# A change to a kernel

A Trainium2 kernel in raw Bass. Each change is traced through the code before it is run; then its result is given, and at the end why.

## The inputs

From the reference program:

~~~python
kernel_name = 'mk_gnn_resnorm_d4_gnn_r64_7b1b7d'
~~~

The reference program's inputs, by name, type and shape:

~~~text
x: float32 [50000, 128]
src: int32 [12500]
dst: int32 [12500]
edge_attr_128: float32 [12500, 128]
edge_weight: float32 [12500]
L0_gnn_W_conv: float32 [128, 128]
L0_gnn_b_conv: float32 [128]
L0_gnn_W_aggr: float32 [256, 128]
L0_gnn_b_aggr: float32 [128]
L1_gnn_weight: float32 [128, 128]
L1_gnn_bias: float32 [128]
L2_gnn_u: float32 [1, 128]
L2_gnn_W1: float32 [256, 128]
L2_gnn_b1: float32 [128]
L2_gnn_g1: float32 [128]
L2_gnn_be1: float32 [128]
L2_gnn_W2: float32 [256, 128]
L2_gnn_b2: float32 [128]
L2_gnn_g2: float32 [128]
L2_gnn_be2: float32 [128]
L3_gnn_W: float32 [128, 128]
L3_gnn_b: float32 [128]
~~~

## The kernel

This version passes the check below. Parts that the changes do not touch are left out, as marked.

~~~python
import numpy as np
import concourse.bass as bass
from concourse import mybir
from contextlib import ExitStack
P = 128
D = 128
G = 7
NODES, EDGES = 50000, 12500
NT = 392
NG = NT // G
NPAD = P * NT
ET = 98
# ... lines 13 to 15 left out
CW = 132
# ... lines 17 to 22 left out
class Step:
    def __init__(self, sem, lead=0, base=0):
        self.sem, self.lead, self.base = sem, lead, base
    def done(self, q):
        return q + (1 + self.lead + self.base)
    def prev(self, q):
        return q + (self.lead + self.base)
    def prev2(self, q):
        return q + (self.lead + self.base - 1)
class Mark:
    def __init__(self, sem, at):
        self.sem, self.at = sem, at
# ... lines 35 to 37 left out
    def __init__(self, sem, per, base=0):
        self.sem, self.per, self.base = sem, per, base
    def at(self, q, j):
        return q * self.per + (self.base * self.per + j)
    def done(self, q):
        return self.at(q, self.per)
    def prev(self, q):
        return self.at(q, 0)
def build(nc, x, xT, edge_attr, dst1, src, weight, W_conv_T, b_conv, W_aggr, b_aggr, W_l1, b_l1,
# ... lines 47 to 52 left out
    with ctx:
# ... lines 54 to 57 left out
        def step(name, lead=0):
            return Step(sem(name), lead)
        def dram(name, shape, dt=f32):
            return nc.dram_tensor(name, shape, dt, kind="Internal").ap()
        def scratch(i):
            return WK[:, i, :].rearrange("p (k f) -> p k f", k=G)
# ... lines 64 to 72 left out
        WK = sb("WK", [P, 12, G * D])
        XM = sb("XM", [P, G, CW])
# ... lines 75 to 97 left out
        MASK = sb("MASK", [P, NT])
# ... lines 99 to 104 left out
        SS1, SD1, R1, SS2, SD2, R2, RM, SS3, SD3, R3, NDD, EM, CS, RW = (small[:, n, :] for n in range(14))
# ... lines 106 to 122 left out
        KP, KS = WK[:, 3, 256:256 + ET], WK[:, 3, 384:384 + ET]
        RR = RCD[:, :]
        LK = WK[:, 6, 0:2 * ET].rearrange("p (t c) -> p t c", c=2)
        ones_t = WK[:, 6, 2 * ET:2 * ET + NT]
        rt = WK[0:1, 6, 0:6 * D].rearrange("a (r f) -> a r f", r=6)
        rest = WK[0:1, 6, 5 * D:6 * D]
        parts = WK[0:1, 2, 512:512 + 3 * D // 2].bitcast(bf16).rearrange("a (r f) -> a r f", r=3)
        GM, GP = WK[:, 7, 0:D + 1], WK[:, 7, 256:256 + D]
        iota_i = WK[:, 5, 0:NT].bitcast(i32)
        iota_h = WK[:, 5, NT:NT + NT // 2].bitcast(f16)
        OHP = WK[:, 10, :].bitcast(f16)[:, 0:4 * P].rearrange("p (a b c) -> p a b c", a=2, b=2)
        OHT = WK[:, 11, :].bitcast(f16)[:, 0:4 * NT].rearrange("p (a b c) -> p a b c", a=2, b=2)
        deg = WK[:, 7, 0:NT]; degout = WK[:, 8, 0:NT]
        cum = WK[:, 7, NT:2 * NT]; posn = WK[:, 8, NT:2 * NT]
        tabs = WK[:, 9, 0:2 * NT].rearrange("p (t c) -> p t c", c=2)
        tri = WK[:, 6, 0:P]
        carried = sem("waits_carried")
        consts = sem("constants_made")
        s_keys, s_wts, s_w32 = sem("keys_loaded"), sem("weights_loaded"), sem("previous_keys_loaded")
        vlink, glink = sem("vector_link"), sem("gpsimd_link")
        def marks(name, n):
            s_ = sem(name)
            return [Mark(s_, m + 1) for m in range(n)]
        (zeros, keys_f, idx_ready, comp_ready, lk_diag, cmask0, hist_out, rowtot, tab_ready, ns_in, ns_ready,
         bn_v1, bn_t1, bn_done1, gr, gr_p, bn_v2, bn_t2, bn_done2) = marks("vector_events", 19)
        (comp_mm, keys_T, lk_mm, rowoff, bn_b1, gr_mm, gr_q, bn_b2) = marks("tensor_events", 8)
        (ns_sq, bn_a1, bn_a2) = marks("scalar_events", 3)
        (cmask, mask1) = marks("gpsimd_events", 2)
        oh, ohmm = step("onehots_built"), step("onehots_counted", 1)
        zgroup = sem("zero_group_stored")
        tab_stored = sem("lookup_stored")
        rk_l, eq_built = [sem("rowkeys0"), sem("rowkeys1")], step("eq_built", 1)
        p1 = {k: step("p1_" + k, 1 if k in ("mm", "xm") else 0) for k in
              ("mm", "sq", "sqrt", "r", "s", "sq2", "sqrt2", "r2", "rm", "x2", "xm", "gram")}
        p1_x, p1_st = [sem("nodes_x0"), sem("nodes_x1")], [sem("p1_stored0"), sem("p1_stored1")]
        ag = {k: step("agg_" + k) for k in ("eqf", "m", "mmT", "aT", "mmP", "p", "cnt")}
        ag_st = [sem("agg_stored0"), sem("agg_stored1")]
        bd_l, bd_mm, bd_r, bd_sc = sem("boundary_rows_loaded"), sem("boundary_product"), sem("boundary_rows_ready"), sem("boundary_scattered")
        edge_sems, counted = {}, {}
        def edge_steps(*names):
            out_ = {}
            for k in names:
                if k not in edge_sems:
                    edge_sems[k], counted[k] = sem("edges_" + k), 0
                out_[k] = Step(edge_sems[k], 1 if k in ("raw", "y", "s", "eaT", "T", "z") else 0, counted[k])
                counted[k] += EG
            return out_
        xs = edge_steps("ix", "T", "aT", "mm", "raw", "ys")
        lk = edge_steps("ix")
        s1 = edge_steps("ix", "c", "rc", "nd", "y", "sq", "sqrt", "r", "rw", "x1")
        s2 = edge_steps("ix", "a", "a2", "s", "bn", "ag", "sqrt", "r", "x2", "keep", "eaT", "eaTc", "xT", "xTc", "z1", "zc", "sq", "stat", "em")
        d1 = edge_steps("ix", "T", "aT", "mm", "c", "rc", "nd", "y", "sq", "sqrt", "r", "x1", "a", "s", "bn", "ag", "sqrt2", "r2", "x2")
        s4 = edge_steps("ix", "cp", "T", "aT", "mm", "z")
        h1 = edge_steps("v1", "v", "exp", "t", "s1")
        s5 = edge_steps("v1", "v", "exp", "t", "s1", "s", "bn", "ag", "rw")
        d3 = edge_steps("v1", "v", "exp", "t", "s", "bn", "ag", "u", "u2", "bn2", "ag2", "o")
        lk_use = step("lookup_used", 1)
        gathered = [sem("gathered0"), sem("gathered1")]
        s2_ea = [sem("edge_features0"), sem("edge_features1")]
        bn_v, bn_t, bn_done, bn_b, bn_a = (bn_v1, bn_v2), (bn_t1, bn_t2), (bn_done1, bn_done2), (bn_b1, bn_b2), (bn_a1, bn_a2)
        d1_p, d1_st = sem("d1_sums"), sem("d1_stored")
        d2 = {k: step("d2_" + k, 1 if k in ("z", "T") else 0) for k in ("T", "aT", "mm", "z", "sq", "stat", "em")}
        d2_x, d2_p, d2_st = [sem("d2_x0"), sem("d2_x1")], [sem("d2_p0"), sem("d2_p1")], [sem("d2_stored0"), sem("d2_stored1")]
        p2 = {k: step("p2_" + k, 1 if k in ("t", "o") else 0) for k in ("T", "xT", "neg", "exp", "t", "bn", "ag", "u", "sq", "o")}
        for k in ("mm", "s"):
            p2[k] = Step(p1[k].sem, p1[k].lead, NG + 1)
# ... lines 189 to 195 left out
        def wait(eng, st, value):
            eng.wait_ge(st.sem if isinstance(st, (Step, Chain)) else st, value)
        def hold(eng):
            eng.sem_inc(carried, 1)
        def over(t):
            return t.unsqueeze(1).broadcast_to([P, G, D])
        def span(q):
            return bass.ds(q * G, G)
# ... lines 204 to 210 left out
        def _(sp):
# ... lines 212 to 224 left out
            def p1_load(q, u):
                wait(sp, p1["mm"], p1["mm"].prev2(q))
                sp.dma_start(WK[:, u, :], xT[bass.ds(q, 1), :, :].rearrange("a p c -> p (a c)")).then_inc(p1_x[u], 16)
            def p1_store(q, u):
                wait(sp, p1["x2"], p1["x2"].done(q))
                sp.dma_start(x2_dram[bass.ds(q, 1), :, :].rearrange("a p c -> p (a c)"), WK[:, 4 + u, :]).then_inc(p1_st[u], 16)
            def table_view(n, q, width):
                return table[n].rearrange("(t p) w -> p t w", p=P)[:, span(q), 0:width]
# ... lines 233 to 252 left out
            for n in range(4):
                sp.dma_start(x2_dram[NG + n, :, :].rearrange("p (k f) -> p k f", k=G), XM[:, :, 0:D]).then_inc(zgroup, 16)
# ... lines 255 to 258 left out
            def keys_load(q, u):
                wait(sp, eq_built, eq_built.prev2(q))
# ... lines 261 to 286 left out
            with sp.Fori(0, EG // 2) as i:
                for u in (0, 1):
                    q = i * 2 + u
                    wait(sp, s2["eaT"], s2["eaT"].prev2(q))
                    sp.dma_start(scratch(10 + u), edge_attr.rearrange("(t p) f -> p t f", p=P)[:, span(q), :]).then_inc(s2_ea[u], 16)
# ... lines 292 to 294 left out
            wait(sp, p1["gram"], p1["gram"].prev(NG))
            for u in (0, 1):
                sp.wait_ge(p1_x[u], 16 * (NG // 2 + 1))
            def d1_load(q):
                wait(sp, d1["s"], d1["s"].prev(q))
                sp.dma_start(XM[:, :, :], table_view(0, q, CW)).then_inc(d1_p, 16)
                sp.dma_start(scratch(1), table_view(1, q, D)).then_inc(d1_p, 16)
            def loop_f(q, i, u, more):
# ... lines 303 to 305 left out
                wait(sp, d1["x2"], d1["x2"].done(q))
# ... lines 307 to 312 left out
            def d2_load(q, u):
                wait(sp, d2["T"], d2["T"].prev2(q))
                sp.dma_start(WK[:, u, :], xd_dram[bass.ds(q, 1), :, :].rearrange("a p c -> p (a c)")).then_inc(d2_x[u], 16)
                wait(sp, d2["z"], d2["z"].prev2(q))
                sp.dma_start(scratch(3 + u), table_view(2, q, D)).then_inc(d2_p[u], 16)
            def loop_g(q, i, u, more):
                if more:
                    d2_load(q + 1, 1 - u)
                wait(sp, d2["z"], d2["z"].done(q))
# ... lines 322 to 324 left out
            def p2_load(q, u):
                wait(sp, p2["t"], p2["t"].prev2(q))
                sp.dma_start(WK[:, u, :], x2_dram[bass.ds(q, 1), :, :].rearrange("a p c -> p (a c)")).then_inc(p2_x[u], 16)
            def p2_store(q, u):
                wait(sp, p2["o"], p2["o"].done(q))
                sp.dma_start(out.rearrange("(p t) f -> p t f", p=P)[:, span(q), :], GS[:, u, :, 0:D]).then_inc(p2_st[u], 16)
# ... lines 331 to 334 left out
            wait(sp, d2["stat"], d2["stat"].prev(EG))
# ... lines 336 to 339 left out
            wait(sp, p2["t"], p2["t"].done(0))
# ... lines 341 to 373 left out
        def _(pool):
# ... lines 375 to 383 left out
            def gather_group(q, u, ix, index, rows_of, width):
                hold(pool)
                pool.tensor_copy(IX[:, u, :], index[:, span(q)]).then_inc(ix.sem, 1)
# ... lines 387 to 392 left out
            with pool.Fori(0, EG // 2) as i:
                for u in (0, 1):
                    q = i * 2 + u
                    wait(pool, xs["raw"], xs["raw"].prev2(q))
                    wait(pool, xs["T"], xs["T"].prev2(q))
                    gather_group(q, u, xs["ix"], SRCI, x, D)
# ... lines 399 to 402 left out
            pool.affine_select(out=MASK[:, :], in_=MASK[:, :], compare_op=ALU.is_gt, fill=0.0,
                               base=NODES, pattern=[[-1, NT]], channel_multiplier=-NT).then_inc(mask1.sem, 1)
            pool.wait_ge(tab_stored, 16)
            with pool.Fori(0, EG // 2) as i:
                for u in (0, 1):
                    q = i * 2 + u
                    wait(pool, lk_use, lk_use.prev2(q))
# ... lines 410 to 417 left out
            with pool.Fori(0, EG // 2) as i:
                for u in (0, 1):
                    q = i * 2 + u
                    wait(pool, s1["y"], s1["y"].prev2(q))
                    gather_group(q, u, s1["ix"], POSI, table[0], CW)
            scatter_boundary(1, D)
            with pool.Fori(0, EG // 2) as i:
                for u in (0, 1):
                    q = i * 2 + u
                    wait(pool, s2["s"], s2["s"].prev2(q))
                    gather_group(q, u, s2["ix"], POSI, table[1], D)
            wait(pool, s2["s"], s2["s"].prev(EG))
            with pool.Fori(0, EG // 2) as i:
                for u in (0, 1):
                    q = i * 2 + u
                    wait(pool, d1["T"], d1["T"].prev2(q))
                    gather_group(q, u, d1["ix"], DSTI, x, D)
                    bn_done1.passed(pool)
                    wait(pool, h1["s1"], h1["s1"].prev(q))
                    pool.tensor_tensor(scratch(9), Z[:, span(q), :], over(bn1B[:, 0, :]), ALU.mult).then_inc(h1["v1"].sem, 1)
# ... lines 438 to 441 left out
            with pool.Fori(0, EG // 2) as i:
                for u in (0, 1):
                    q = i * 2 + u
                    wait(pool, s4["z"], s4["z"].prev2(q))
                    gather_group(q, u, s4["ix"], POSI, table[2], D)
            def p2_add(q, u):
                wait(pool, p2["exp"], p2["exp"].done(q))
                pool.tensor_tensor(scratch(3), scratch(3), scratch(u), ALU.add).then_inc(p2["t"].sem, 1)
            wait(pool, s4["z"], s4["z"].prev(EG))
            pool.sem_inc(p2["t"].sem, 1)
# ... lines 452 to 454 left out
            with pool.Fori(0, EG // 2) as i:
                for u in (0, 1):
                    q = i * 2 + u
                    wait(pool, s5["s1"], s5["s1"].prev(q))
                    pool.tensor_tensor(scratch(9), Z[:, span(q), :], over(bn2B[:, 0, :]), ALU.mult).then_inc(s5["v1"].sem, 1)
# ... lines 460 to 463 left out
            with pool.Fori(0, EG // 2) as i:
                for u in (0, 1):
# ... lines 466 to 474 left out
                    pool.tensor_tensor(XM[:, :, 0:D], XM[:, :, 0:D], scratch(8), ALU.add).then_inc(d3["u2"].sem, 1)
# ... lines 476 to 484 left out
        def _(pe):
# ... lines 486 to 490 left out
            for st in (ohmm, p1["mm"], s2["eaT"], xs["T"], d2["T"]):
                pe.sem_inc(st.sem, 1)
# ... lines 493 to 506 left out
            with pe.Fori(0, EG // 2) as i:
                for u in (0, 1):
                    q = i * 2 + u
                    wait(pe, gathered[u], i * (16 * G) + (0 * 8 * G * EG + 16 * G))
                    wait(pe, xs["aT"], xs["aT"].prev(q))
                    for k in range(G):
                        last = pe.transpose(pYt[:, k, :], GS[:, u, k, 0:D], ident[:, :])
                    last.then_inc(xs["T"].sem, 1)
# ... lines 515 to 521 left out
                    wait(pe, xs["ys"], xs["ys"].prev(q))
                    wait(pe, xs["aT"], xs["aT"].done(q))
# ... lines 524 to 526 left out
                    last.then_inc(xs["mm"].sem, 1)
# ... lines 528 to 532 left out
            def p1_mm(q, h, u, to=pX, by_turns=False):
                wait(pe, p1_x[u], h * 16 + 16)
                wait(pe, p1["s"], p1["s"].prev2(q) if by_turns else p1["s"].prev(q))
# ... lines 536 to 538 left out
                last.then_inc(p1["mm"].sem, 1)
            def p1_gram(q):
                wait(pe, p1["xm"], p1["xm"].done(q))
                for k in range(G):
                    last = mm(acc[:, 0, 0:D + 1], XM[:, k, 0:D], XM[:, k, 0:D + 1], start=False, stop=False, skip_group_check=True)
                last.then_inc(p1["gram"].sem, 1)
# ... lines 545 to 600 left out
            def loop_e(q, i, u, more):
                wait(pe, s2["eaTc"], s2["eaTc"].done(q))
                wait(pe, s2["x2"], s2["x2"].done(q))
# ... lines 604 to 644 left out
                last.then_inc(d1["mm"].sem, 1)
# ... lines 646 to 657 left out
            def g_transpose(q, h, u):
                wait(pe, d2_x[u], h * 16 + 16)
                wait(pe, d2["z"], d2["z"].prev(q))
                for k in range(G):
                    last = pe.transpose(pXt[:, k, :], scratch(u)[:, k, :], ident[:, :])
                last.then_inc(d2["T"].sem, 1)
                wait(pe, s4["aT"], s4["aT"].prev(q))
                wait(pe, s4["cp"], s4["cp"].done(q))
                for k in range(G):
                    last = pe.transpose(pYt[:, k, :], scratch(M)[:, k, :], ident[:, :])
                last.then_inc(s4["T"].sem, 1)
            def loop_g(q, i, u, more):
                wait(pe, d2["aT"], d2["aT"].done(q))
                for k in range(G):
                    last = mm(pXt[:, k, :], scratch(2)[:, k, :], w2a[:, :], start=True, stop=True)
                last.then_inc(d2["mm"].sem, 1)
                wait(pe, s4["z"], s4["z"].prev(q))
                wait(pe, s4["aT"], s4["aT"].done(q))
                for k in range(G):
                    last = mm(pZt[:, k, :], scratch(WAT)[:, k, :], w2a[:, :], start=True, stop=True)
                last.then_inc(s4["mm"].sem, 1)
                if more:
                    g_transpose(q + 1, i + u, 1 - u)
                wait(pe, d2["em"], d2["em"].done(q))
                wait(pe, d2["sq"], d2["sq"].done(q))
# ... lines 683 to 685 left out
                last.then_inc(d2["stat"].sem, 1)
# ... lines 687 to 696 left out
            def p2_transpose(q, h, u):
                wait(pe, p2_x[u], h * 16 + 16)
                wait(pe, p2["xT"], p2["xT"].prev(q))
                for k in range(G):
                    last = pe.transpose(pXt[:, k, :], scratch(u)[:, k, :], ident[:, :])
                last.then_inc(p2["T"].sem, 1)
            def p2_product(q):
                wait(pe, p2["s"], p2["s"].prev(q))
                wait(pe, p2["xT"], p2["xT"].done(q))
# ... lines 706 to 708 left out
                last.then_inc(p2["mm"].sem, 1)
            def p2_group(q, h, u):
                p2_product(q + 2)
                p2_transpose(q + 3, h, u)
            pe.wait_ge(bias_l, 32)
            p2_transpose(0, 0, 0)
            p2_product(0)
            p2_transpose(1, 0, 1)
            p2_product(1)
            p2_transpose(2, 1, 0)
            def loop_h(q, i, u, more):
                agg_sums(3, q)
                if more:
                    p2_group(q + 1, i + 2, u)
                agg_product(3, q, w3)
            p2_group(0, 1, 1)
            each_group(pe, loop_h)
            boundary(3, D)
            with pe.Fori(0, EG // 2) as i:
                for u in (0, 1):
                    q = i * 2 + u
                    for n in range(3):
                        r = (q * 3) + (EG + n)
                        p2_group(r, i * 3 + (EG // 2 + (3 * u + n + 3) // 2), (u + n + 1) % 2)
        @block.scalar
        def _(act):
            A = act.activation
            def square_sums(src_t, junk, ss, st):
                for k in range(G):
                    last = A(junk[:, k, 0:D], src_t[:, k, :], ACT.Square, accum_out=ss[:, k:k + 1])
                last.then_inc(st.sem, 1)
            def p1_first(q, u, of=pX):
                wait(act, p1["xm"], p1["xm"].prev2(q))
                wait(act, p1["sqrt"], p1["sqrt"].prev(q))
                wait(act, p1["mm"], p1["mm"].done(q))
                hold(act)
                square_sums(tiles(of), scratch(2 + u), SS1, p1["sq"])
                wait(act, p1["sq"], p1["sq"].done(q))
                wait(act, p1["r"], p1["r"].prev(q))
                hold(act)
                A(SD1, SS1, ACT.Sqrt, bias=eps_ln[:, 0:1], scale=1.0 / D).then_inc(p1["sqrt"].sem, 1)
            def p1_second(q, u):
                wait(act, p1["gram"], p1["gram"].prev(q))
                wait(act, p1["sqrt2"], p1["sqrt2"].prev(q))
                wait(act, p1["s"], p1["s"].done(q))
                hold(act)
                square_sums(scratch(2 + u), XM, SS2, p1["sq2"])
                wait(act, p1["sq2"], p1["sq2"].done(q))
# ... lines 757 to 762 stand in the diff
                hold(act)
                A(scratch(EQF), EQ[:, span(q), :], ACT.Copy).then_inc(ag["eqf"].sem, 1)
            def agg_sums(n, q):
                a = q + n * EG
                wait(act, ag["mmP"], ag["mmP"].prev(a))
                wait(act, ag["mmT"], ag["mmT"].done(a))
                hold(act)
                A(scratch(WAT), pYt, ACT.Copy).then_inc(ag["aT"].sem, 1)
            def agg_rows(n, q, i, u):
                a = q + n * EG
                wait(act, ag_st[u], (i + n * (EG // 2)) * 16)
                wait(act, ag["mmP"], ag["mmP"].done(a))
                if n == 0:
                    wait(act, ag["cnt"], ag["cnt"].done(a))
                hold(act)
                A(PT[:, u, :, 0:D], pZt, ACT.Copy).then_inc(ag["p"].sem, 1)
# ... lines 779 to 785 stand in the diff
                    q = i * 2 + u
                    wait(act, gathered[u], i * (16 * G) + (0 * 8 * G * EG + 16 * G))
                    hold(act)
                    A(Z[:, span(q), :], GS[:, u, :, 0:D], ACT.Copy).then_inc(xs["raw"].sem, 1)
                    wait(act, xs["mm"], xs["mm"].prev(q))
                    wait(act, xs["T"], xs["T"].done(q))
                    hold(act)
                    A(scratch(WAT), pYt, ACT.Copy).then_inc(xs["aT"].sem, 1)
                    wait(act, xs["mm"], xs["mm"].done(q))
                    hold(act)
                    A(YS[:, span(q), :], pZt, ACT.Copy).then_inc(xs["ys"].sem, 1)
            comp_ready.passed(act)
            act.wait_ge(tab_stored, 16)
            p1_first(0, 0)
            with act.Fori(0, EG // 2) as i:
                for u in (0, 1):
                    q = i * 2 + u
                    p1_first(q + 1, 1 - u, (pY, pX)[u])
                    p1_second(q, u)
            ns_in.passed(act)
            A(NS[:, :], RR, ACT.Sqrt).then_inc(ns_sq.sem, 1)
            ns_ready.passed(act)
            def loop_c(q, i, u, more):
                if more:
                    p1_second(q + (EG + 1), 1 - u)
                agg_sums(0, q)
                if more:
                    wait(act, ag["cnt"], ag["cnt"].done(q))
                    agg_eq(0, q + 1)
# ... lines 815 to 821 left out
            def s1_degree(q):
                wait(act, s1["y"], s1["y"].prev(q))
                wait(act, s1["rc"], s1["rc"].done(q))
                hold(act)
                A(ND[:, span(q)], RC[:, span(q)], ACT.Sqrt).then_inc(s1["nd"].sem, 1)
            def s1_norm(q):
                wait(act, ag["mmT"], ag["mmT"].prev(q + EG))
                wait(act, s1["y"], s1["y"].done(q))
                hold(act)
                for k in range(G):
                    last = A(scratch(M)[:, k, :], YS[:, bass.ds(q * G + k, 1), :].rearrange("p a f -> p (a f)"), ACT.Square, accum_out=SS3[:, k:k + 1])
                last.then_inc(s1["sq"].sem, 1)
                wait(act, s1["r"], s1["r"].prev(q))
                wait(act, s1["sq"], s1["sq"].done(q))
                hold(act)
                A(SD3, SS3, ACT.Sqrt, bias=eps_ln[:, 0:1], scale=1.0 / D).then_inc(s1["sqrt"].sem, 1)
# ... lines 838 to 854 left out
            def s2_first(q):
# ... lines 856 to 858 left out
                A(SD3, MVS[:, :, 1], ACT.Sqrt, bias=eps_ln[:, 0:1], scale=1.0).then_inc(s2["sqrt"].sem, 1)
# ... lines 860 to 862 left out
                A(scratch(AT2), pYt, ACT.Copy).then_inc(s2["eaTc"].sem, 1)
            def loop_e(q, i, u, more):
                wait(act, s2["x2"], s2["x2"].done(q))
                hold(act)
                A(YS[:, span(q), :], scratch(M), ACT.Copy).then_inc(s2["keep"].sem, 1)
                wait(act, s2["xT"], s2["xT"].done(q))
                hold(act)
                A(scratch(WAT), pYt, ACT.Copy).then_inc(s2["xTc"].sem, 1)
# ... lines 871 to 875 left out
                A(Z[:, span(q), :], pZt, ACT.Copy).then_inc(s2["zc"].sem, 1)
                A(scratch(EQF), pZt, ACT.Square).then_inc(s2["sq"].sem, 1)
# ... lines 878 to 885 left out
            A(rt[:, 3, :], rt[:, 2, :], ACT.Sqrt).then_inc(bn_a[0].sem, 1)
            bn_done[0].passed(act)
            def f_first(q):
                agg_eq(2, q)
                wait(act, h1["s1"], h1["s1"].prev(q))
                wait(act, h1["v"], h1["v"].done(q))
                hold(act)
                A(scratch(10), scratch(9), ACT.Exp).then_inc(h1["exp"].sem, 1)
                A(sc[:, 6:7], eps_ln[:, 0:1], ACT.Sqrt)
            def d1_copy(q):
# ... lines 896 to 898 left out
                A(scratch(2), pXt, ACT.Copy).then_inc(d1["aT"].sem, 1)
            def loop_f(q, i, u, more):
# ... lines 901 to 903 left out
                A(NDD, RCD[:, span(q)], ACT.Sqrt).then_inc(d1["nd"].sem, 1)
# ... lines 905 to 909 left out
                A(SD3, SS3, ACT.Sqrt, bias=eps_ln[:, 0:1], scale=1.0 / D).then_inc(d1["sqrt"].sem, 1)
# ... lines 911 to 917 left out
                A(SD2, MVS[:, :, 1], ACT.Sqrt, bias=eps_ln[:, 0:1], scale=1.0).then_inc(d1["sqrt2"].sem, 1)
# ... lines 919 to 923 left out
            def g_keep(q):
                wait(act, s4["T"], s4["T"].prev(q))
                hold(act)
                A(scratch(M), YS[:, span(q), :], ACT.Copy).then_inc(s4["cp"].sem, 1)
            def g_copy(q):
                wait(act, d2["mm"], d2["mm"].prev(q))
                wait(act, d2["T"], d2["T"].done(q))
                hold(act)
                A(scratch(2), pXt, ACT.Copy).then_inc(d2["aT"].sem, 1)
                wait(act, s4["mm"], s4["mm"].prev(q))
                wait(act, s4["T"], s4["T"].done(q))
                hold(act)
                A(scratch(WAT), pYt, ACT.Copy).then_inc(s4["aT"].sem, 1)
            def loop_g(q, i, u, more):
                if more:
                    g_keep(q + 1)
                wait(act, d2["stat"], d2["stat"].prev(q))
                wait(act, d2["z"], d2["z"].done(q))
                hold(act)
                A(scratch(EQF), scratch(5 if u == 0 else 10), ACT.Square).then_inc(d2["sq"].sem, 1)
# ... lines 944 to 949 left out
            A(rt[:, 3, :], rt[:, 2, :], ACT.Sqrt).then_inc(bn_a[0].sem, 1)
            bn_done[1].passed(act)
            def p2_copy(q):
                wait(act, p2["mm"], p2["mm"].prev(q))
                wait(act, p2["T"], p2["T"].done(q))
                hold(act)
                A(scratch(2), pXt, ACT.Copy).then_inc(p2["xT"].sem, 1)
            def p2_exp(q):
                wait(act, p2["s"], p2["s"].prev(q))
                wait(act, p2["mm"], p2["mm"].done(q))
                hold(act)
                A(scratch(3), pWt, ACT.Relu, scale=-1.0).then_inc(p2["neg"].sem, 1)
                wait(act, p2["neg"], p2["neg"].done(q))
                hold(act)
                A(scratch(3), scratch(3), ACT.Exp, scale=-1.0).then_inc(p2["exp"].sem, 1)
            def p2_square(q, h, u):
                wait(act, p2_st[u], h * 16)
                wait(act, inv, inv.done(q))
                wait(act, p2["u"], p2["u"].done(q))
                hold(act)
                for k in range(G):
                    last = A(GS[:, u, k, 0:D], scratch(10 + u)[:, k, :], ACT.Square, bias=NB[:, G + k:G + k + 1], scale=1.0,
                             accum_out=SS1[:, k:k + 1])
                last.then_inc(p2["sq"].sem, 1)
            def norm_rows(out_, rows_, n, st):
                for k in range(G):
                    last = A(out_(k), rows_(k), ACT.Identity, bias=NB[:, n * G + k:n * G + k + 1], scale=RS[:, n * G + k:n * G + k + 1])
                last.then_inc(st.sem, 1)
            def p2_out(q, u):
                wait(act, p2["sq"], p2["sq"].done(q))
                wait(act, inv, inv.done(q + 1))
                hold(act)
                norm_rows(lambda k: GS[:, u, k, 0:D], lambda k: scratch(10 + u)[:, k, :], 2, p2["o"])
# ... lines 983 to 987 left out
            def s5_exp(q):
# ... lines 989 to 991 left out
                A(XM[:, :, 0:D], scratch(9), ACT.Exp).then_inc(s5["exp"].sem, 1)
# ... lines 993 to 1018 left out
                p2_out(r, v)
            def d3_out(q):
                wait(act, inv, inv.done(q * 3 + (EG + 2) + 1))
                hold(act)
                norm_rows(lambda k: YS[:, bass.ds(q * G + k, 1), :].rearrange("p a f -> p (a f)"), lambda k: XM[:, k, 0:D], 3, d3["o"])
            def d3_exp(q):
                wait(act, d3["u"], d3["u"].prev(q))
                wait(act, d3["v"], d3["v"].done(q))
                hold(act)
                A(scratch(9), scratch(7), ACT.Exp).then_inc(d3["exp"].sem, 1)
            def loop_i(q, i, u, more):
                i_step(q, i, u, 2)
                if more:
                    i_step(q + 1, i + u, 1 - u, 0)
                    i_step(q + 1, i + u, 1 - u, 1, lambda: d3_exp(q + 1), lambda: d3_out(q))
                else:
                    d3_out(q)
            i_step(0, 0, 0, 0)
            i_step(0, 0, 0, 1, lambda: d3_exp(0))
            each_group(act, loop_i)
        @block.vector
        def _(dve):
            chain = [0]
            def link(ins):
                chain[0] += 1
                ins.then_inc(vlink, 1)
                dve.wait_ge(vlink, chain[0])
            ts, tt, stt = dve.tensor_scalar, dve.tensor_tensor, dve.scalar_tensor_tensor
            def row(t, q, k):
# ... lines 1048 to 1054 stand in the diff
            dve.memset(MV[:, :, :, :], 0.0)
            dve.memset(eps_ln[:, :], LN_EPS)
            dve.memset(ZH[:, :], 0.0)
            dve.memset(PT[:, :, :, :], 0.0)
            dve.memset(ones_t, 1.0)
            dve.memset(Cmat[:, :], 0.0)
            dve.memset(XM[:, :, :], 0.0).then_inc(zeros.sem, 1)
            zeros.passed(dve)
            dve.wait_ge(s_keys, 64)
            dve.tensor_copy(kt[:, 0:3, :], kti[:, 0:3, :]).then_inc(keys_f.sem, 1)
            dve.wait_ge(consts, 4)
            dve.tensor_copy(iota_h, iota_i)
            dve.tensor_copy(sc[:, 1:2], sc[:, 0:1].bitcast(i32))
            keys_T.passed(dve)
            dve.tensor_copy(KD[:, :], pZ[:, 0:ET])
            dve.tensor_copy(KP, pZ[:, ET:2 * ET])
            dve.tensor_copy(KS, pZ[:, 2 * ET:3 * ET])
            link(dve.tensor_copy(WE[:, :], pZ[:, 3 * ET:4 * ET]))
            dve.tensor_copy(SRCI[:, :], KS)
            dve.tensor_copy(DSTI[:, :], KD[:, :]).then_inc(idx_ready.sem, 1)
            for key, p_, t_ in ((KD[:, :], PD, TD), (KS, PS_, TS_)):
                link(ts(p_, key, -(NT - 1) / 2.0, 1.0 / NT, ALU.add, ALU.mult))
                link(ts(p_, p_, ROUND, None, ALU.add))
                link(ts(p_, p_, -ROUND, None, ALU.add))
                link(stt(out=t_, in0=p_, scalar=-float(NT), in1=key, op0=ALU.mult, op1=ALU.add))
            link(ts(REAL[:, :], KD[:, :], float(NODES), None, ALU.is_lt))
            link(tt(REP[:, :], KD[:, :], KP, ALU.not_equal))
            link(tt(REP[:, :], REP[:, :], REAL[:, :], ALU.mult))
            link(ts(RC[:, :], REP[:, :], -NOWHERE, NOWHERE, ALU.mult, ALU.add))
            link(tt(RC[:, :], RC[:, :], KD[:, :], ALU.add))
            dve.tensor_copy(OUTI[:, :], RC[:, :])
            dve.wait_ge(s_wts, 16 * 19)
            def split(row_):
                link(dve.tensor_copy(parts[:, 0, :], row_))
                link(tt(rest, row_, parts[:, 0, :], ALU.subtract))
                link(dve.tensor_copy(parts[:, 1, :], rest))
                link(tt(rest, rest, parts[:, 1, :], ALU.subtract))
                link(dve.tensor_copy(parts[:, 2, :], rest))
            def centre(w, rows_, scratch_col):
                link(dve.tensor_reduce(scratch_col, w, axis=AX.X, op=ALU.add))
                link(ts(scratch_col, scratch_col, 1.0 / D, None, ALU.mult))
                link(ts(w, w, scratch_col, None, ALU.subtract))
            link(tt(wM[:, :], wM[:, :], ident[:, :], ALU.add))
# ... lines 1098 to 1101 left out
            link(tt(b0row, pY[0:1, 0:D], rows[:, 6, :], ALU.add))
            centre(b0row, 1, sc[0:1, 2:3])
            link(ts(cB[:, :], blB[:, :], 0.0, None, ALU.max))
# ... lines 1105 to 1108 left out
            link(ts(wk_b[0:ET, 0:ET], ident[0:ET, 0:ET], kt[:, 0, P - 1:P], None, ALU.mult))
            dve.sem_inc(lk_diag.sem, 1)
            lk_mm.passed(dve)
            ts(Cmat[0:ET, :], pY[0:ET, 512:512 + ET], kt[:, 0, 0:1], None, ALU.is_equal).then_inc(cmask0.sem, 1)
            link(ts(wk_a[0:ET, 0:P], kt[:, 0, :], kt[:, 0, P - 1:P], None, ALU.is_equal))
            link(dve.tensor_reduce(sc[0:ET, 2:3], wk_a[0:ET, 0:P], axis=AX.X, op=ALU.add))
            link(ts(sc[0:ET, 3:4], sc[0:ET, 2:3], float(P), None, ALU.is_ge))
            link(ts(sc[0:ET, 4:5], kt[:, 1, 0:1], kt[:, 0, P - 1:P], None, ALU.is_equal))
            link(tt(sc[0:ET, 3:4], sc[0:ET, 3:4], sc[0:ET, 4:5], ALU.mult))
            link(tt(sc[0:ET, 1:2], sc[0:ET, 1:2], sc[0:ET, 2:3], ALU.subtract))
            link(stt(out=sc[0:ET, 1:2], in0=sc[0:ET, 3:4], scalar=NOWHERE, in1=sc[0:ET, 1:2], op0=ALU.mult, op1=ALU.add))
            link(dve.tensor_copy(REPI[0:ET, :], sc[0:ET, 1:2]))
            with dve.Fori(0, EG // 2) as i:
                for u in (0, 1):
                    q = i * 2 + u
                    for k in range(G):
                        t = q * G + k
                        v = (u * G + k) % 2
                        wait(dve, ohmm, ohmm.prev2(t))
                        ts(OHP[:, v, 0, :], iota_h[:, 0:P], PD[:, bass.ds(t, 1)], None, ALU.is_equal)
                        ts(OHT[:, v, 0, :], iota_h[:, 0:NT], TD[:, bass.ds(t, 1)], None, ALU.is_equal)
                        ts(OHP[:, v, 1, :], iota_h[:, 0:P], PS_[:, bass.ds(t, 1)], None, ALU.is_equal)
                        ts(OHT[:, v, 1, :], iota_h[:, 0:NT], TS_[:, bass.ds(t, 1)], None, ALU.is_equal).then_inc(oh.sem, 1)
            wait(dve, ohmm, ohmm.prev(ET + 1))
            wait(dve, xs["ys"], xs["ys"].prev(EG))
            dve.tensor_copy(degout, acc[:, 1, 0:NT])
            link(dve.tensor_copy(deg, acc[:, 0, 0:NT]))
            dve.sem_inc(hist_out.sem, 1)
            link(dve.tensor_tensor_scan(cum, ones_t, deg, 0.0, ALU.mult, ALU.add))
            dve.sem_inc(rowtot.sem, 1)
            rowoff.passed(dve)
            link(dve.tensor_copy(sc[:, 5:6], pY[:, 0:1]))
            link(tt(posn, cum, deg, ALU.subtract))
            link(ts(posn, posn, sc[:, 5:6], None, ALU.add))
            link(ts(MASK[:, :], deg, 0.0, None, ALU.is_equal))
            link(ts(cum, posn, -1.0, float(ZERO_ROW), ALU.mult, ALU.add))
            link(tt(cum, cum, MASK[:, :], ALU.mult))
            dve.tensor_copy(tabs[:, :, 0], degout)
            link(tt(tabs[:, :, 1], posn, cum, ALU.add))
            dve.sem_inc(tab_ready.sem, 1)
            mask1.passed(dve)
            def invert(st, q, r, sd, after):
                wait(dve, after, after.done(q))
                dve.reciprocal(r, sd).then_inc(st.sem, 1)
            def p1_first(q, u, of=pX):
                wait(dve, p1["s"], p1["s"].prev(q))
                invert(p1["r"], q, R1, SD1, p1["sqrt"])
                wait(dve, p1["r"], p1["r"].done(q))
                for k in range(G):
                    last = stt(out=scratch(2 + u)[:, k, :], in0=tiles(of)[:, k, :], scalar=R1[:, k:k + 1], in1=cB[:, :],
# ... lines 1159 to 1178 stand in the diff
                p1_first(q + (n * EG + 1), 1 - u)
            def boundary(n, width):
                dve.wait_ge(bd_mm, n + 1)
                tt(LR[0:ET, 0:width], LR[0:ET, 0:width], pZ[0:ET, 0:width], ALU.add).then_inc(bd_r, 1)
            p1_first(0, 0)
            with dve.Fori(0, EG // 2) as i:
                for u in (0, 1):
                    q = i * 2 + u
                    wait(dve, gathered[u], i * (16 * G) + (1 * 8 * G * EG + 16 * G))
                    hold(dve)
                    dve.tensor_copy(LK[:, span(q), :], GS[:, u, :, 0:2]).then_inc(lk_use.sem, 1)
                    wait(dve, rk_l[u], i * 16 + 16)
                    for k in range(G):
                        last = ts(row(EQ, q, k), WK[:, 10 + u, k * P:(k + 1) * P].bitcast(i32), col(KD, q, k), None, ALU.is_equal)
                    last.then_inc(eq_built.sem, 1)
                    p1_first(q + 1, 1 - u, (pY, pX)[u])
                    p1_this(0, q, i, u)
            wait(dve, eq_built, eq_built.prev(EG))
            wait(dve, lk_use, lk_use.prev(EG))
            dve.memset(EQ[:, ET - 1, LASTROWS:P], 0.0)
            dve.tensor_copy(POSI[:, :], LK[:, :, 1])
            link(ts(RR, LK[:, :, 0], 1.0, None, ALU.max))
            link(dve.reciprocal(RR, RR))
            dve.sem_inc(ns_in.sem, 1)
            ns_sq.passed(dve)
            dve.sem_inc(ns_ready.sem, 1)
            with dve.Fori(0, EG // 2) as i:
# ... lines 1206 to 1212 stand in the diff
                    last.then_inc(ag["m"].sem, 1)
# ... lines 1214 to 1219 stand in the diff
                    q = i * 2 + u
                    wait(dve, gathered[u], i * (16 * G) + (2 * 8 * G * EG + 16 * G))
                    ts(CS, GS[:, u, :, D], 1.0, None, ALU.max).then_inc(s1["c"].sem, 1)
                    wait(dve, s1["c"], s1["c"].done(q))
                    hold(dve)
                    dve.reciprocal(RC[:, span(q)], CS).then_inc(s1["rc"].sem, 1)
                    p1_this(2, q, i, u)
                    wait(dve, s1["nd"], s1["nd"].done(q))
                    for k in range(G):
                        last = stt(out=row(YS, q, k), in0=GS[:, u, k, 0:D], scalar=col(ND, q, k), in1=row(YS, q, k),
                                   op0=ALU.mult, op1=ALU.add)
                    last.then_inc(s1["y"].sem, 1)
                    p1_next(2, q, u)
                    wait(dve, ag["m"], ag["m"].prev(q + EG))
                    invert(s1["r"], q, R3, SD3, s1["sqrt"])
                    wait(dve, s1["r"], s1["r"].done(q))
                    tt(RW, R3, NS[:, span(q)], ALU.mult).then_inc(s1["rw"].sem, 1)
                    wait(dve, s1["rw"], s1["rw"].done(q))
                    for k in range(G):
                        last = ts(scratch(M)[:, k, :], row(YS, q, k), RW[:, k:k + 1], None, ALU.mult)
                    last.then_inc(ag["m"].sem, 1)
                    wait(dve, ag["m"], ag["m"].done(q + EG))
                    for k in range(G):
                        last = ts(row(YS, q, k), row(YS, q, k), R3[:, k:k + 1], None, ALU.mult)
                    last.then_inc(s1["x1"].sem, 1)
            boundary(1, D)
            def moments(st_bn, rows_, n):
                for k in range(G):
# ... lines 1248 to 1258 left out
            def inverse_roots(c, a, b, *after):
# ... lines 1260 to 1272 left out
                for st, value in after:
                    wait(dve, st, value)
                then(ts(v, mv[:, cols, 1], LN_EPS, None, ALU.add))
                if b > 2:
                    then(ts(RV[:, use[2]], SS1, 1.0 / D, LN_EPS, ALU.mult, ALU.add))
                then(ts(bits, v.bitcast(i32), 1, None, ALU.logical_shift_right))
                then(ts(bits, bits, -1.0, SEED, ALU.mult, ALU.add))
                for _ in range(NEWTON):
                    then(tt(t, y, y, ALU.mult))
                    then(stt(out=t, in0=t, scalar=-0.5, in1=v, op0=ALU.mult, op1=ALU.mult))
                    then(stt(out=y, in0=t, scalar=1.5, in1=y, op0=ALU.add, op1=ALU.mult))
                if b > 2:
                    then(tt(NB[:, use[2]], NB[:, use[1]], RS[:, use[2]], ALU.mult))
# ... lines 1286 to 1288 left out
            def norm(out_, rows_, mean, r, st):
                for k in range(G):
                    last = ts(out_[:, k, :], rows_(k), mean[:, k, 0:1], r[:, k:k + 1], ALU.subtract, ALU.mult)
                last.then_inc(st.sem, 1)
            with dve.Fori(0, EG // 2) as i:
                for u in (0, 1):
# ... lines 1295 to 1301 left out
                    stt(out=GS[:, u, :, 0:D], in0=GS[:, u, :, 0:D], scalar=0.0, in1=YS[:, span(q), :],
# ... lines 1303 to 1311 left out
                    norm(scratch(M), lambda k: GS[:, u, k, 0:D], MVS, R3, s2["x2"])
                    wait(dve, s2["stat"], s2["stat"].prev(q))
                    wait(dve, s2["x2"], s2["x2"].done(q))
                    hold(dve)
                    dve.tensor_copy(EM, REAL[:, span(q)]).then_inc(s2["em"].sem, 1)
                    dve.sem_inc(s2["s"].sem, 1)
                    p1_next(3, q, u)
            def batch_norm(n, sums, count, b, gamma, beta, to):
                link(ts(rt[:, 0:2, :], sums, 1.0 / count, None, ALU.mult))
                link(tt(rt[:, 2, :], rt[:, 0, :], rt[:, 0, :], ALU.mult))
                link(tt(rt[:, 2, :], rt[:, 1, :], rt[:, 2, :], ALU.subtract))
                link(ts(rt[:, 2, :], rt[:, 2, :], 0.0, BN_EPS, ALU.max, ALU.add))
# ... lines 1324 to 1326 left out
                link(tt(bnrow[:, 0, :], rt[:, 4, :], gamma, ALU.mult))
                link(tt(rt[:, 0, :], rt[:, 0, :], b, ALU.add))
                link(tt(rt[:, 0, :], b, rt[:, 0, :], ALU.subtract))
                link(tt(rt[:, 0, :], rt[:, 0, :], bnrow[:, 0, :], ALU.mult))
                link(tt(bnrow[:, 1, :], rt[:, 0, :], beta, ALU.add))
# ... lines 1332 to 1335 left out
            wait(dve, p1["s"], p1["s"].prev(NG + 1))
            batch_norm(1, acc[0:1, 1, 0:2 * D].rearrange("a (r f) -> a r f", r=2), EDGES, rows[:, 0, :], rows[:, 1, :], rows[:, 2, :], bn1B[:, :, :])
            dve.sem_inc(bn_done[0].sem, 1)
            with dve.Fori(0, EG // 2) as i:
                for u in (0, 1):
                    q = i * 2 + u
                    wait(dve, h1["exp"], h1["exp"].done(q))
                    ts(scratch(10), scratch(10), 1.0, -1.0, ALU.min, ALU.add).then_inc(h1["t"].sem, 1)
                    wait(dve, ag["mmT"], ag["mmT"].prev(q + 2 * EG))
                    wait(dve, h1["t"], h1["t"].done(q))
                    stt(out=scratch(M), in0=scratch(9), scalar=0.0, in1=scratch(10), op0=ALU.max, op1=ALU.add).then_inc(h1["s1"].sem, 1)
                    wait(dve, h1["s1"], h1["s1"].done(q))
                    dve.sem_inc(ag["m"].sem, 1)
                    wait(dve, d1_p, q * 32 + 32)
                    ts(CS, XM[:, :, D], 1.0, None, ALU.max).then_inc(d1["c"].sem, 1)
                    wait(dve, d1["c"], d1["c"].done(q))
                    hold(dve)
                    dve.reciprocal(RCD[:, span(q)], CS).then_inc(d1["rc"].sem, 1)
                    wait(dve, d1["nd"], d1["nd"].done(q))
                    wait(dve, d1["x2"], d1["x2"].prev(q))
                    wait(dve, d1["mm"], d1["mm"].done(q))
                    for k in range(G):
                        last = stt(out=scratch(4)[:, k, :], in0=XM[:, k, 0:D], scalar=NDD[:, k:k + 1], in1=pXt[:, k, :], op0=ALU.mult, op1=ALU.add)
# ... lines 1359 to 1364 left out
                    for k in range(G):
                        last = ts(scratch(4)[:, k, :], scratch(4)[:, k, :], R3[:, k:k + 1], None, ALU.mult)
# ... lines 1367 to 1371 left out
                    invert(d1["r2"], q, R2, SD2, d1["sqrt2"])
                    wait(dve, d1_st, q * 16)
                    wait(dve, d1["r2"], d1["r2"].done(q))
                    norm(scratch(3), lambda k: scratch(4)[:, k, :], MVS, R2, d1["x2"])
            boundary(2, D)
            with dve.Fori(0, EG // 2) as i:
                for u in (0, 1):
# ... lines 1379 to 1382 left out
                    wait(dve, d2["mm"], d2["mm"].done(q))
                    for k in range(G):
                        last = stt(out=zslot[:, k, :], in0=scratch(3 + u)[:, k, :], scalar=col(RCD, q, k), in1=pXt[:, k, :], op0=ALU.mult, op1=ALU.add)
                    last.then_inc(d2["z"].sem, 1)
                    wait(dve, d2["stat"], d2["stat"].prev(q))
                    hold(dve)
                    dve.tensor_copy(EM, REP[:, span(q)]).then_inc(d2["em"].sem, 1)
                    wait(dve, gathered[u], i * (16 * G) + (5 * 8 * G * EG + 16 * G))
                    wait(dve, s4["mm"], s4["mm"].done(q))
                    for k in range(G):
                        last = stt(out=row(Z, q, k), in0=GS[:, u, k, 0:D], scalar=col(RC, q, k), in1=pZt[:, k, :], op0=ALU.mult, op1=ALU.add)
                    last.then_inc(s4["z"].sem, 1)
            wait(dve, p1["gram"], p1["gram"].prev(NG))
            wait(dve, s4["T"], s4["T"].prev(EG))
# ... lines 1397 to 1399 left out
            link(tt(GP, pX[:, 0:D], w2a[:, :], ALU.mult))
            dve.sem_inc(gr_p.sem, 1)
            gr_q.passed(dve)
            wait(dve, d2["stat"], d2["stat"].prev(EG))
            link(dve.tensor_copy(rt[:, 0:2, :], acc[0:1, 1, 0:2 * D].rearrange("a (r f) -> a r f", r=2)))
            link(tt(rt[:, 0, :], rt[:, 0, :], pX[0:1, 512:512 + D], ALU.add))
            link(tt(rt[:, 1, :], rt[:, 1, :], pY[0:1, 0:D], ALU.add))
            batch_norm(2, rt[:, 0:2, :], NODES, rows[:, 3, :], rows[:, 4, :], rows[:, 5, :], bn2B[:, :, :])
            link(tt(w2s[:, :], w2a[:, :], bn2B[:, 0, :], ALU.mult))
            split(bnrow[:, 1, :])
            dve.sem_inc(bn_done[0].sem, 1)
            def p2_first(q, u, beside=()):
                steps = list(beside) + [lambda: None] * 2
                wait(dve, p2["t"], p2["t"].done(q))
                stt(out=scratch(4 + u), in0=pWt, scalar=0.0, in1=scratch(3), op0=ALU.max, op1=ALU.add).then_inc(p2["s"].sem, 1)
                steps[0]()
                wait(dve, p2["s"], p2["s"].done(q))
                moments(p2["bn"], lambda k: scratch(4 + u)[:, k, :], 1)
                steps[1]()
                mean_var(p2["bn"], p2["ag"], q, 1)
                for step_ in steps[2:]:
                    step_()
            def p2_last(q, u):
                wait(dve, p2["o"], p2["o"].prev2(q))
# ... lines 1424 to 1426 left out
                last.then_inc(p2["u"].sem, 1)
            def p2_roots(q, a, b, *after):
                inverse_roots(q + 1, a, b, (p2["sq"], p2["sq"].done(q)), (p2["ag"], p2["ag"].done(q + 1)),
                              (p2["o"], p2["o"].prev(q)), (p2["u"], p2["u"].done(q)), *after)
            p2_first(0, 0)
            inverse_roots(0, 1, 2, (p2["ag"], p2["ag"].done(0)))
            with dve.Fori(0, EG // 2) as i:
                for u in (0, 1):
                    q = i * 2 + u
                    p2_last(q, u)
                    def elu_low():
                        wait(dve, s5["exp"], s5["exp"].done(q))
                        stt(out=XM[:, :, 0:D], in0=XM[:, :, 0:D], scalar=1.0, in1=YS[:, span(q), :], op0=ALU.min, op1=ALU.add).then_inc(s5["t"].sem, 1)
                    def elu_high():
                        wait(dve, s5["t"], s5["t"].done(q))
                        stt(out=XM[:, :, 0:D], in0=scratch(9), scalar=0.0, in1=XM[:, :, 0:D], op0=ALU.max, op1=ALU.add).then_inc(s5["s1"].sem, 1)
                    def elu_stats():
                        wait(dve, s5["s1"], s5["s1"].done(q))
                        stats(s5["bn"], s5["ag"], q, lambda k: XM[:, k, 0:D], 0)
                    p2_first(q + 1, 1 - u, (elu_low, elu_high, elu_stats))
                    p2_roots(q, 0, 3, (s5["ag"], s5["ag"].done(q)))
                    tt(RW, RS[:, 0:G], WE[:, span(q)], ALU.mult).then_inc(s5["rw"].sem, 1)
                    wait(dve, ag["mmT"], ag["mmT"].prev(q + 3 * EG))
                    wait(dve, s5["rw"], s5["rw"].done(q))
                    norm(scratch(M), lambda k: XM[:, k, 0:D], MVS, RW, ag["m"])
# ... lines 1452 to 1454 left out
            with dve.Fori(0, EG // 2) as i:
                for u in (0, 1):
# ... lines 1457 to 1474 left out
                    for k in range(G):
                        last = stt(out=XM[:, k, 0:D], in0=scratch(9)[:, k, :], scalar=RS[:, k:k + 1], in1=b3B[:, :], op0=ALU.mult, op1=ALU.add)
                    last.then_inc(d3["u"].sem, 1)
                    p2_last(r + 2, u)
                    def sum_moments():
                        wait(dve, d3["u2"], d3["u2"].done(q))
                        moments(d3["bn2"], lambda k: XM[:, k, 0:D], 3)
# ... lines 1482 to 1516 left out
~~~

## The check

Each version is built for the chip and then run in the instruction-level simulator with its race detector on. The run must end, and the outputs must be finite and agree with the reference within bounds. A version can fail by a data race, a semaphore race, a deadlock, NaN or inf, wrong values, a read of memory that it has not written, or a refusal by the build. The simulator fills memory that was never written with NaN and refuses most reads of bytes that still belong to an earlier tile.

## Change 1, to the kernel above

~~~diff
--- before.py
+++ after.py
@@ -757,6 +757,11 @@
                 wait(act, p1["r2"], p1["r2"].prev(q))
                 hold(act)
                 A(SD2, SS2, ACT.Sqrt, bias=eps_ln[:, 0:1], scale=1.0 / D).then_inc(p1["sqrt2"].sem, 1)
+                wait(act, p1["rm"], p1["rm"].done(q))
+                hold(act)
+                for k in range(G):
+                    last = A(XM[:, k, 0:D], scratch(2 + u)[:, k, :], ACT.Copy, scale=RM[:, k:k + 1])
+                last.then_inc(p1["xm"].sem, 1)
             def agg_eq(n, q):
                 a = q + n * EG
                 wait(act, ag["mmT"], ag["mmT"].prev(a))
@@ -779,7 +784,7 @@
             def agg(n, q, i, u):
                 agg_sums(n, q)
                 agg_rows(n, q, i, u)
-            for st in (xs["raw"], p2["o"]):
+            for st in (xs["raw"], p2["o"], p1["xm"]):
                 act.sem_inc(st.sem, 1)
             with act.Fori(0, EG // 2) as i:
                 for u in (0, 1):
@@ -1048,7 +1053,7 @@
                 return t[:, bass.ds(q * G + k, 1), :].rearrange("p a f -> p (a f)")
             def col(t, q, k):
                 return t[:, bass.ds(q * G + k, 1)]
-            for st in (lk_use, eq_built, p1["xm"], s1["y"], s2["s"], s4["z"], d2["z"]):
+            for st in (lk_use, eq_built, s1["y"], s2["s"], s4["z"], d2["z"]):
                 dve.sem_inc(st.sem, 1)
             dve.memset(ones[:, :], 1.0)
             dve.memset(ones3[:, :], 1.0)
@@ -1159,20 +1164,15 @@
                                op0=ALU.mult, op1=ALU.add)
                 last.then_inc(p1["s"].sem, 1)
             def p1_second(q, h, u):
-                wait(dve, p1["xm"], p1["xm"].prev(q))
                 invert(p1["r2"], q, R2, SD2, p1["sqrt2"])
                 wait(dve, p1_st[u], h * 16)
                 wait(dve, p1["r2"], p1["r2"].done(q))
-                tt(RM, R2, MASK[:, span(q)], ALU.mult).then_inc(p1["rm"].sem, 1)
+                tt(RM, R2, MASK[:, span(q)], ALU.mult)
+                hold(dve)
+                dve.tensor_copy(XM[:, :, D], MASK[:, span(q)]).then_inc(p1["rm"].sem, 1)
                 for k in range(G):
                     last = ts(scratch(4 + u)[:, k, :], scratch(2 + u)[:, k, :], R2[:, k:k + 1], None, ALU.mult)
                 last.then_inc(p1["x2"].sem, 1)
-                wait(dve, p1["rm"], p1["rm"].done(q))
-                hold(dve)
-                dve.tensor_copy(XM[:, :, D], MASK[:, span(q)])
-                for k in range(G):
-                    last = ts(XM[:, k, 0:D], scratch(2 + u)[:, k, :], RM[:, k:k + 1], None, ALU.mult)
-                last.then_inc(p1["xm"].sem, 1)
             def p1_this(n, q, i, u):
                 p1_second(q + n * EG, i + n * (EG // 2), u)
             def p1_next(n, q, u):
@@ -1206,7 +1206,6 @@
                 for u in (0, 1):
                     q = i * 2 + u
                     p1_this(1, q, i, u)
-                    p1_next(1, q, u)
                     wait(dve, ag["mmT"], ag["mmT"].prev(q))
                     for k in range(G):
                         last = ts(scratch(M)[:, k, :], row(Z, q, k), col(NS, q, k), None, ALU.mult)
@@ -1214,6 +1213,7 @@
                     wait(dve, ag_st[u], i * 16)
                     wait(dve, ag["eqf"], ag["eqf"].done(q))
                     dve.tensor_reduce(PT[:, u, :, D], scratch(EQF), axis=AX.X, op=ALU.add).then_inc(ag["cnt"].sem, 1)
+                    p1_next(1, q, u)
             boundary(0, CW)
             with dve.Fori(0, EG // 2) as i:
                 for u in (0, 1):
~~~

### Trace

1. Hunks in order.
   - ACT `p1_second`: adds a wait on `p1["rm"]`, a hold, seven `Copy` activations with `scale=RM[:, k:k + 1]` from `scratch(2 + u)` into `XM[:, k, 0:D]`, and the increment of `p1["xm"]`.
   - ACT opening increments: gain `p1["xm"]`.
   - DVE opening increments: lose `p1["xm"]`.
   - DVE `p1_second`: loses the `xm.prev(q)` wait, the `rm.done(q)` wait and the seven `XM` products. The `XM[:, :, D]` copy moves ahead of the `x2` products and carries the `rm` increment.
   - DVE loop for table 0 aggregation: `p1_next(1, q, u)` moves from just after `p1_this` to after the `cnt` reduction.

2. Operand legality and counts. `RM` is a [P, G] fp32 slice, so `RM[:, k:k+1]` is a per-partition scale. The Trainium skill's ScalarE page allows scale as a `[128,1]` pointer operand, and source and destination are both SBUF. `p1["xm"]` has lead 1: the opening increment gives 1, group 0 gives 2, and `done(0)` = 0 + 1 + 1 = 2. With ACT now making both kinds of increment, the count is unchanged. No space is added.

3. Does `RM` reach ACT complete? `tt(RM, R2, MASK...)` has no increment of its own; the following `tensor_copy(XM[:, :, D], ...)` carries `rm`. The skill's PSUM page calls the VectorE queue strict FIFO, and the kernel elsewhere hangs one increment on the last of seven DVE writes. ACT waits for `rm.done(q)` = q + 1. The first read follows the write, so this closes.

4. Can DVE overwrite `RM` or `XM[:, :, D]` too early now that `xm.prev(q)` is gone? DVE at q waits for `sqrt2.done(q)` inside `invert`. ACT issues that Sqrt after `wait(act, p1["gram"], p1["gram"].prev(q))`, which at q = 1 means one gram done. PE's gram 0 waits for `xm.done(0)` = 2. So the chain is xm(0), gram(0), sqrt2(1), r2(1), RM(1). It protects both the old `RM` reads on ACT and the gram's reads of column D. Closed by the `gram.prev(q)` wait.

5. The new ACT write of `XM[:, k, 0:D]` against its neighbours. The junk output of `square_sums(scratch(2 + u), XM, SS2, ...)` goes to the same bytes, and `sq2.done(q)` is waited on before the Sqrt, so the rewrite comes later. DVE's column D is disjoint from columns 0:D. PE reads after `xm.done(q)`. `xm` also covers column D, since ACT waited for `rm` before it. Closed.

6. What did the old `xm` increment cover besides `XM`? In the old order DVE ran `x2` (seven reads of `scratch(2 + u)`), then the `XM` products, and only then incremented `xm`. An `xm` count of q + 2 therefore also said that `x2(q)` had finished reading `scratch(2 + u)`. The consumer is ACT `p1_first`: `wait(act, p1["xm"], p1["xm"].prev2(q))`, then `square_sums(tiles(of), scratch(2 + u), SS1, p1["sq"])`, which overwrites `scratch(2 + u)`. Now `xm(q)` follows `rm(q)`, and `rm(q)` is incremented before `x2(q)` is issued. The question is whether some other wait orders `x2(q)` before that overwrite.

7. First trips of the loop after `p1_first(0, 0)`.
   - DVE, q = 0, u = 0: `p1_first(1, 1, pY)`, then `p1_this(0, 0, ...)`: r2(0), RM(0), column D with rm = 1, then seven `ts` reading `scratch(2)` for x2(0).
   - ACT, q = 0: `p1_first(1, 1, pY)`, then `p1_second(0, 0)`: Sqrt, wait rm >= 1, seven copies from `scratch(2)`, xm = 2.
   - ACT, q = 1, u = 1: `p1_first(2, 0, pX)`: wait xm >= `prev2(2)` = 2 + 1 - 1 = 2, met by ACT itself; wait sqrt >= 2, its own; wait `mm.done(2)` = 4; then it writes `scratch(2)`.
   
   ACT can thus write `scratch(2)` once rm(0) and mm(2) are done.

8. Does mm(2) carry x2(0)? PE `p1_mm(2)` waits for `p1_x[u]` and for `s.prev2(2)` = 1 or `s.prev(2)` = 2. The increment s = 2 is s(1), made in DVE `p1_first(1)`, which DVE issues before `p1_this(0)`. Neither setting reaches x2(0). The load behind `p1_x` waits only for `p1["mm"].prev2(q)`. DVE's next increments after x2(0) are lk_use(1) and eq_built(1), with s(2) later needing mm(2) itself. The PE loop body around `p1_mm` in this phase is left out; the printed waits of `p1_mm` give no edge.

9. Other possible edges. `p1_first(2)` waits for `r.prev(2)` only after its squares. `p1["x2"]` is waited on by SP in `p1_store`, whose `p1_st` completion goes to DVE, not to ACT ahead of the squares. ACT's latest DVE edge before the write is rm(0), which precedes x2(0). The engines are independent, so the write of `scratch(2)` by ACT and its read by DVE in x2(0) are unordered. The pattern repeats at a middle trip: at q = 20, ACT `p1_first(22, 0)` waits xm >= 22, which is xm(20), while x2(20) may still read `scratch(2)`. The last trip, q = 55, has `p1_second(55)` on `scratch(3)`, and a later `p1_first(57)` is in lines left out.

10. The moved `p1_next(1, q, u)`: is there a cycle? ACT `loop_c(q)` runs `p1_second(q + 57)` first, which needs s(q + 57) from the moved call and then rm(q + 57) from the next DVE trip. DVE reaches the moved call after `eqf.done(q)`, and `agg_eq(0, q + 1)` in the previous ACT trip supplied that eqf. The count needs no later ACT work, so for the printed lines there is no cycle; moving the call even leaves m(q) and cnt(q) issued first.

11. The s1 and s2 loops keep `p1_next` before `invert(s1["r"], ...)` or at the end. ACT now blocks in `p1_second` until the following DVE trip. Whether ACT's call stands before `s1_norm(q)`, which DVE needs to reach that trip, lies in lines 838 to 854, which are left out. That would be a later fault if present.

12. Weighing. The unordered overwrite of `scratch(2 + u)` is met in the first trips of the first p1 loop and exists on every trip there, by the printed waits. A stall in later loops is only possible and comes later. The forecast is a data race between ACT's `square_sums` junk write and DVE's `x2` read of the same WK slot.

Verdict before the run: it fails with a data race (chance of passing: 6 in 100).

### Result

The version failed with a data race.

~~~text
RaceCondition: Single-core race (core 0)
WRITE(WK) without proper synchronization with prior op READ(WK) which is DVE instruction #497, but this WRITE is only synchronized with DVE instructions through #496.
Prior Instruction I-6889 : DVE TensorScalarPtr out=[dt.float32@WK_set+3584:[[10752, 128], [1, 128]]] in=[dt.float32@WK_set+1792:[[10752, 128], [1, 128]], dt.float32@small_set+35:[[98, 128], [1, 1]]] op0=AluOpType.mult reverse0=False op1=AluOpType.bypass reverse1=False apply_transpose=False is_tensor_scalar_addr=False is_scalar_tensor_tensor=False is_tensor_tensor_scan=False negate_second_output=False 
Current Instruction I-3818 : ACT Activation out=[dt.float32@WK_set+1792:[[10752, 128], [1, 128]], dt.float32@small_set:[[98, 128], [1, 1]]] in=[dt.float32@pX_set:[[1024, 128], [1, 128]], 0, 1, 0] func=ActivationFunctionType.Square 
~~~

## Trying a fix

Steps 6 to 9 found it. DVE #497 reads WK_set+1792, scratch(2), scaled by small_set+35, which is R2: the first x2 product. ACT's Square from pX_set overwrites it. The wait reaches only #496, the column D copy carrying rm. So rm must follow x2.

~~~diff
--- before.py
+++ after.py
@@ -1168,10 +1168,10 @@
                 wait(dve, p1_st[u], h * 16)
                 wait(dve, p1["r2"], p1["r2"].done(q))
+                for k in range(G):
+                    last = ts(scratch(4 + u)[:, k, :], scratch(2 + u)[:, k, :], R2[:, k:k + 1], None, ALU.mult)
+                last.then_inc(p1["x2"].sem, 1)
                 tt(RM, R2, MASK[:, span(q)], ALU.mult)
                 hold(dve)
                 dve.tensor_copy(XM[:, :, D], MASK[:, span(q)]).then_inc(p1["rm"].sem, 1)
-                for k in range(G):
-                    last = ts(scratch(4 + u)[:, k, :], scratch(2 + u)[:, k, :], R2[:, k:k + 1], None, ALU.mult)
-                last.then_inc(p1["x2"].sem, 1)
             def p1_this(n, q, i, u):
                 p1_second(q + n * EG, i + n * (EG // 2), u)
~~~

With rm raised after the seven x2 reads, ACT's xm(q) implies x2(q), and its prev2 wait in p1_first then covers the overwrite. Counts and space stay the same, and x2 needs nothing from rm, so the reorder adds no cycle. The remaining risk is a stall in the s1 loop, where the order of ACT's p1_second and s1_norm is left out, or a left-out wait that used xm to cover DVE work. Chance of passing: 77 in 100.

The patched version passed the check.

The run confirms that raising `rm` after the seven `x2` reads removes the race; the forecast's stall in the s1 loop, a guess at left-out lines, did not appear, and the patched version was not run on a chip. "So rm must follow x2" is too strong: any edge from `x2(q)` to ACT's overwrite would do. The patch cures the fault but orders more than needed, giving up the overlap of ACT's `xm` copies with the `x2` reads of one group.

## Why change 1 failed

A semaphore count raised by a compute instruction covers that instruction, its engine's earlier compute and what that engine had by then waited for, and nothing that the engine issues after it. Before the change the seven `x2` reads preceded the `xm` increment in DVE's order, so ACT's `xm` wait in `p1_first` protected the slot. The rule comes from the code plus the Trainium skill's overview, where engines are independent and synchronize only through semaphores. On a chip the hazard is real, but whether the write overtakes the read depends on timing: not run.

The trace in hindsight. Steps 6 to 8 decided it, and they hold.

Step 9 is false in "at q = 20", "The last trip, q = 55" and `p1_first(57)`: the loop runs `EG // 2` pairs, and ET = 98 with G = 7 gives EG = 14, so q ends at 13 and the last `p1_first` there is of group 14; the race pattern itself is unaffected. Step 10 is false in "s(q + 57)", "rm(q + 57)" and "`p1_second(q + 57)`": `q + (EG + 1)` is q + 15.

Step 11 rested on left-out lines. The patched version keeps the moved `p1_next` and ACT's `xm`, and its run met no deadlock, which settles the doubts of steps 10 and 11 for that version.

To carry over. When a semaphore increment moves to another engine or ahead of other instructions, list every earlier access its old position covered. For each one, find a wait that still orders it before the next access that conflicts with it: the next overwrite after a read, and the next read or overwrite after a write.
